# A change to a kernel

A Trainium2 kernel in Tile. Each change is traced through the code before it is run; then its result is given, and at the end why.

## The inputs

From the reference program:

~~~python
kernel_name = 'mk_recurrent_d1_jaxref_r2_0768df'
_drawn_inputs = setup_inputs
def setup_inputs(seed: int=0):
    np.random.seed(seed)
    _w = jnp.asarray
    def _L0_attn_setup():
        import jax, jax.numpy as jnp
        import numpy as np
        B, T, D, R = (8, 1024, 1024, 4)
        key = jax.random.key(seed)
        ks = jax.random.split(key, 9)
        u = jax.random.normal(ks[0], (B, T, D), dtype=jnp.float32)
        a = 3.0 + 0.2 * jax.random.uniform(ks[1], (D,), dtype=jnp.float32)
        b = 0.02 * jax.random.normal(ks[2], (D,), dtype=jnp.float32)
        c = 0.02 * jax.random.normal(ks[3], (D,), dtype=jnp.float32)
        d = 0.02 * jax.random.normal(ks[4], (D,), dtype=jnp.float32)
        gate_w = jax.random.normal(ks[5], (D, D), dtype=jnp.float32) / np.float32(np.sqrt(D))
        gate_b = jnp.zeros((D,), dtype=jnp.float32)
        d_lr_u = 0.02 * jax.random.normal(ks[6], (D, R), dtype=jnp.float32)
        d_lr_v = 0.02 * jax.random.normal(ks[7], (R, D), dtype=jnp.float32)
        return {'u': u, 'a': a, 'b': b, 'c': c, 'd': d, 'gate_w': gate_w, 'gate_b': gate_b, 'd_lr_u': d_lr_u, 'd_lr_v': d_lr_v}
    _L0_attn_in = _L0_attn_setup()
    def _L0_ffn_setup():
        import jax, jax.numpy as jnp
        import numpy as np
        TOP_K = 2
        key = jax.random.key(seed)
        ks = jax.random.split(key, 5)
        B, S, D, INTER, E = (4, 1024, 1024, 1024, 8)
        x = jax.random.normal(ks[0], (B, S, D), dtype=jnp.float32)
        w1 = jax.random.normal(ks[1], (INTER, D), dtype=jnp.float32) * (1.0 / np.sqrt(D))
        w3 = jax.random.normal(ks[2], (INTER, INTER), dtype=jnp.float32) * (1.0 / np.sqrt(INTER))
        w2 = jax.random.normal(ks[3], (D, INTER), dtype=jnp.float32) * (1.0 / np.sqrt(INTER))
        wr = jax.random.normal(ks[4], (E, D), dtype=jnp.float32) * (1.0 / np.sqrt(D))
        return {'x': x, 'w1': w1, 'w3': w3, 'w2': w2, 'wr': wr}
    _L0_ffn_in = _L0_ffn_setup()
    _d = {'L0_attn_u': _L0_attn_in['u'], 'L0_attn_a': _L0_attn_in['a'], 'L0_attn_b': _L0_attn_in['b'], 'L0_attn_c': _L0_attn_in['c'], 'L0_attn_d': _L0_attn_in['d'], 'L0_attn_gate_w': _L0_attn_in['gate_w'], 'L0_attn_gate_b': _L0_attn_in['gate_b'], 'L0_attn_d_lr_u': _L0_attn_in['d_lr_u'], 'L0_attn_d_lr_v': _L0_attn_in['d_lr_v'], 'L0_ffn_w1': _L0_ffn_in['w1'], 'L0_ffn_w3': _L0_ffn_in['w3'], 'L0_ffn_w2': _L0_ffn_in['w2'], 'L0_ffn_wr': _L0_ffn_in['wr']}
    _x0 = _d['L0_attn_u']
    _d['L0_attn_u'] = jax.random.normal(jax.random.fold_in(jax.random.key(seed), 1), (4, 1024, 1024), dtype=_x0.dtype)
    del _x0
    return _d
def setup_inputs(seed=0):
    import zlib
    import numpy as np
    out = dict(_drawn_inputs(seed))
    spreads = {'L0_attn_gate_b': (0.0, 0.8)}
    factors = {'L0_attn_a': 8.0,
     'L0_attn_b': 8.0,
     'L0_attn_c': 8.0,
     'L0_attn_gate_w': 4.385,
     'L0_attn_d_lr_u': 8.0,
     'L0_attn_d_lr_v': 8.0,
     'L0_ffn_w1': 7.842,
     'L0_ffn_w3': 2.955,
     'L0_ffn_wr': 8.0}
    for name, (base, spread) in spreads.items():
        noise = np.random.default_rng([zlib.crc32(name.encode()), seed]).standard_normal(out[name].shape)
        drawn = base * np.exp(spread * noise) if base else spread * noise
        out[name] = jnp.asarray(drawn.astype(out[name].dtype))
    for name, factor in factors.items():
        out[name] = (out[name] * factor).astype(out[name].dtype)
    return out
~~~

## The kernel

This version passes the check below.

~~~python
import heapq
from collections import deque
from contextlib import ExitStack
import concourse.bass as bass
import concourse.tile as tile
from concourse import mybir
from concourse.masks import make_identity
from concourse._compat import with_exitstack
F32 = mybir.dt.float32
I32 = mybir.dt.int32
U32 = mybir.dt.uint32
AF = mybir.ActivationFunctionType
ALU = mybir.AluOpType
AX = mybir.AxisListType
P = 128
Q = 256
SB = 4 * Q
@with_exitstack
def kernel_body(
    ctx: ExitStack,
    tc: tile.TileContext,
    x: bass.AP,
    xT: bass.AP,
    vecs: bass.AP,
    gw: bass.AP,
    lr_u: bass.AP,
    lr_v: bass.AP,
    w1: bass.AP,
    w3: bass.AP,
    w2: bass.AP,
    wr: bass.AP,
    out: bass.AP,
    T: int,
):
    NTOK, D = x.shape
    KD = D // P
    CG = wr.shape[2]
    E = 8
    R = lr_u.shape[2]
    NS = NTOK // SB
    H = 512
    NT = SB // P
    EPS = 1e-5
    HB = ((0, 0), (0, 1), (1, 0), (1, 1))
    class Pinned:
        def __init__(self, engine):
            self.engine = engine
        def __getattr__(self, name):
            f = getattr(self.engine, name)
            def call(*args, **kwargs):
                r = f(*args, **kwargs)
                tc.keep_in_program_order(r)
                return r
            return call
    nc = tc.nc
    pe, dve, act, pool, sync = (
        Pinned(e) for e in (nc.tensor, nc.vector, nc.scalar, nc.gpsimd, nc.sync)
    )
    const = ctx.enter_context(tc.tile_pool(name="const", bufs=1))
    sp = ctx.enter_context(tc.tile_pool(name="sp", bufs=1))
    cp = ctx.enter_context(tc.tile_pool(name="cp", bufs=2))
    dramp = ctx.enter_context(tc.tile_pool(name="dramp", bufs=1, space=bass.MemoryType.DRAM))
    ps_x = ctx.enter_context(tc.tile_pool(name="ps_x", bufs=2, space=bass.MemoryType.PSUM))
    ps_z = ctx.enter_context(tc.tile_pool(name="ps_z", bufs=2, space=bass.MemoryType.PSUM))
    ps_y = ctx.enter_context(tc.tile_pool(name="ps_y", bufs=1, space=bass.MemoryType.PSUM))
    ps_sm = ctx.enter_context(tc.tile_pool(name="ps_sm", bufs=1, space=bass.MemoryType.PSUM))
    ps_acc = ctx.enter_context(tc.tile_pool(name="ps_acc", bufs=1, space=bass.MemoryType.PSUM))
    class Held:
        def __init__(self, home, uses):
            self.home, self.uses = home, uses
            self.tile = home.popleft()
        def __getitem__(self, key):
            return self.tile[key]
        def drop(self):
            assert self.uses > 0
            self.uses -= 1
            if self.uses == 0:
                self.home.append(self.tile)
    NB, NQ = 20, 18
    IDLE = 14
    blocks = deque(
        const.tile([P, 4, 2 * Q], F32, tag=f"b{i}", name=f"b{i}") for i in range(NB)
    )
    quarters = deque(
        const.tile([P, 2 * Q], F32, tag=f"q{i}", name=f"q{i}") for i in range(NQ)
    )
    def block(uses=1):
        return Held(blocks, uses)
    def quarter(uses=1):
        return Held(quarters, uses)
    ident = const.tile([P, P], F32, tag="ident", name="ident")
    make_identity(nc, ident)
    ones = const.tile([P, P], F32, tag="ones", name="ones")
    pool.memset(ones, 1.0)
    eps = const.tile([P, 1], F32, tag="eps", name="eps")
    pool.memset(eps, EPS)
    x_first = block()
    for n in range(2):
        for t, queue in ((0, sync), (1, act)):
            queue.dma_start(
                x_first[:, 2 * t + n, :], x[t * P : (t + 1) * P, n * H : (n + 1) * H]
            )
    root = const.tile([P, 1], F32, tag="root", name="root")
    act.activation(root, eps, AF.Sqrt)
    sel = const.tile([P, CG], F32, tag="sel", name="sel")
    nc.gpsimd.memset(sel, 0.0)
    ids_i = const.tile([P, E], I32, tag="ids_i", name="ids_i")
    nc.gpsimd.iota(ids_i, pattern=[[1, E]], base=0, channel_multiplier=0)
    ids = const.tile([P, E], F32, tag="ids", name="ids")
    dve.tensor_reduce(
        sel[:, 0:E], ident.rearrange("p (g e) -> p e g", e=CG)[:, 0:E, :], AX.X, ALU.add
    )
    dve.tensor_copy(ids, ids_i)
    wr_sb = const.tile([P, KD, CG], F32, tag="wr", name="wr_sb")
    vec_sb = const.tile([P, 5, KD], F32, tag="vec", name="vec_sb")
    lru_sb = const.tile([P, KD, R], F32, tag="lru", name="lru_sb")
    lrv_sb = const.tile([P, KD, R], F32, tag="lrv", name="lrv_sb")
    usum = const.tile([P, KD, T // H], F32, tag="usum", name="usum")
    ug8 = const.tile([P, KD, E], F32, tag="ug8", name="ug8")
    y = const.tile([P, KD, CG], F32, tag="y", name="y")
    pool.memset(y, 0.0)
    acc = ps_acc.tile([P, H], F32, tag="acc", name="acc")
    todo = []
    seq = [0]
    def at(place, f, *args):
        seq[0] += 1
        heapq.heappush(todo, (place, seq[0], f, args))
    def run_todo(place):
        while todo and todo[0][0] <= place:
            p, _, f, args = heapq.heappop(todo)
            g = f(*args)
            if hasattr(g, "__next__"):
                resume(p, g)
    def resume(p, g):
        step = next(g, None)
        if step is not None:
            at(p + step, resume, p + step, g)
    order = {"u": (1, 2, 5, 6, 7, 4, 3), "m": (1, 5, 6, 2, 7, 4, 3)}
    line = []
    PLAIN_M = (2, 7)
    PLAIN_G = (1, 2)
    for i in order["u"]:
        line += [("u", 0, i, i == 1), ("g", 0, i, i in PLAIN_G)]
    line += [("m", 0, i, i in PLAIN_M) for i in order["m"]]
    for sb in range(1, NS):
        line += [("u", sb, i, False) for i in order["u"]]
        line += [("m", sb, i, False) for i in order["m"]]
    start = {}
    END = 0
    for kind, sb, i, plain in line:
        start[kind, sb, i] = END if kind != "g" else start["u", sb, i] + 3
        END += 8 if plain else 7
    xn = {}
    gates = {}
    def load_xn(sb, I, J, uses):
        t = block(uses)
        sync.dma_start(t.tile, xT[sb, I, J])
        xn[sb, I, J] = t
    def scales(o, v, sd, w):
        r0 = sp.tile([P, w], F32, tag=f"r{w}", name="r0")
        dve.reciprocal(r0, sd)
        e = sp.tile([P, w], F32, tag=f"e{w}", name="e")
        dve.scalar_tensor_tensor(e, r0, -0.5, r0, ALU.mult, ALU.mult)
        dve.tensor_mul(e, e, v)
        dve.scalar_tensor_tensor(o, e, 1.5, r0, ALU.add, ALU.mult)
    def part(t, a):
        return t[:, 2 * a : 2 * a + 2, :].rearrange("p b (k n) -> p (b k) n", n=Q)
    bc0 = {}
    def stats0(I, a, xb, lag):
        mv = sp.tile([P, 2, 2], F32, tag="mv", name=f"mv_{I}{a}")
        for tt in range(2):
            xt = xb[:, 2 * tt : 2 * tt + 2, :]
            bn = sp.tile([P, 2, nc.vector.BN_STATS_DIM], F32, tag=f"bn{tt}", name=f"bn_{I}{a}{tt}")
            for n in range(2):
                dve.bn_stats(bn[:, n, :], xt[:, n, :])
            dve.bn_aggr(mv[:, tt, :], bn)
        xb.drop()
        sd = sp.tile([P, 2], F32, tag="sd2", name=f"sd_{I}{a}")
        act.activation(sd, mv[:, :, 1], AF.Sqrt, bias=eps)
        dg = quarter()
        def diagonals(s, w):
            for tt in range(2):
                dve.tensor_scalar(
                    dg[:, (2 * s + tt) * P : (2 * s + tt + 1) * P],
                    ident,
                    w[:, tt : tt + 1],
                    None,
                    ALU.mult,
                )
        diagonals(0, mv[:, :, 0])
        v = sp.tile([P, 2], F32, tag="v2", name=f"v_{I}{a}")
        dve.tensor_scalar(v, mv[:, :, 1], EPS, None, ALU.add)
        rs = sp.tile([P, 2], F32, tag="rs", name=f"rs_{I}{a}")
        scales(rs, v, sd, 2)
        diagonals(1, rs)
        if (I, a) == (1, 1):
            bc = ps_sm.tile([P, 2, Q], F32, tag="sm", name="bc_11")
        elif (I, a) == (1, 0):
            bc = ps_y.tile([P, 2, Q], F32, tag="Y", name="bc_10")
        else:
            bc = acc.rearrange("p (s n) -> p s n", s=2)
        yield lag
        for s in range(2):
            pe.matmul(
                bc[:, s, :],
                ones,
                dg[:, s * Q : (s + 1) * Q],
                start=True,
                stop=True,
                skip_group_check=True,
            )
        dg.drop()
        bc0[I, a] = [bc[:, s, :] for s in range(2)]
    def norm0(I, a, J):
        p = part(xn[0, I, J], a)
        for s, op in ((0, ALU.subtract), (1, ALU.mult)):
            row = bc0[I, a][s].unsqueeze(1).to_broadcast([P, 4, Q])
            dve.tensor_tensor(p, p, row, op)
    def warm(n):
        for _ in range(n):
            pe.matmul(idle, ones, ident, start=True, stop=True, skip_group_check=True)
    def first_tokens():
        mv = sp.tile([P, 2, 2], F32, tag="mv", name="mv_00")
        bn = [
            sp.tile([P, 2, nc.vector.BN_STATS_DIM], F32, tag=f"bn{t}", name=f"bn_00{t}")
            for t in range(2)
        ]
        for n in range(2):
            for t in range(2):
                dve.bn_stats(bn[t][:, n, :], x_first[:, 2 * t + n, :])
        for t in range(2):
            dve.bn_aggr(mv[:, t, :], bn[t])
        x_first.drop()
        sd = sp.tile([P, 2], F32, tag="sd2", name="sd_00")
        act.activation(sd, mv[:, :, 1], AF.Sqrt, bias=eps)
        dg = quarter()
        rows = [
            ps_acc.tile([P, Q], F32, tag="rows", name="mean_00"),
            ps_sm.tile([P, Q], F32, tag="sm", name="scale_00"),
        ]
        bc0[0, 0] = rows
        def spread(s, w):
            d = dg[:, s * Q : (s + 1) * Q]
            for t in range(2):
                dve.tensor_scalar(
                    d[:, t * P : (t + 1) * P], ident, w[:, t : t + 1], None, ALU.mult
                )
            pe.matmul(rows[s], ones, d, start=True, stop=True, skip_group_check=True)
        spread(0, mv[:, :, 0])
        warm(2)
        v = sp.tile([P, 2], F32, tag="v2", name="v_00")
        dve.tensor_scalar(v, mv[:, :, 1], EPS, None, ALU.add)
        rs = sp.tile([P, 2], F32, tag="rs", name="rs_00")
        scales(rs, v, sd, 2)
        spread(1, rs)
        dg.drop()
        warm(3)
        p = part(xn[0, 0, 0], 0)
        def on(lo, hi, s, op):
            row = rows[s].unsqueeze(1).to_broadcast([P, hi - lo, Q])
            dve.tensor_tensor(p[:, lo:hi, :], p[:, lo:hi, :], row, op)
        on(0, 2, 0, ALU.subtract)
        on(0, 1, 1, ALU.mult)
        on(1, 2, 1, ALU.mult)
        on(2, 4, 0, ALU.subtract)
        on(2, 4, 1, ALU.mult)
    def stats(sb, bcs):
        sums = sp.tile([P, NT], F32, tag="sums", name=f"sums_{sb}")
        sq = sp.tile([P, NT], F32, tag="sq", name=f"sq_{sb}")
        st = sp.tile([P, 2, NT], F32, tag="st", name=f"st_{sb}")
        for n in range(NT // 2):
            xb = block()
            row = sb * SB + n * 2 * P
            sync.dma_start(
                xb.tile.rearrange("p (t h) d -> p t (h d)", t=2),
                x[row : row + 2 * P, :].rearrange("(t p) d -> p t d", p=P),
            )
            at(here[0] + 5, squares, xb, 2 * n, sums, sq, st)
            yield 9 if sb == 1 else 6
        yield 9
        v = sp.tile([P, NT], F32, tag="v8", name=f"v_{sb}")
        dve.tensor_scalar(v, sq, 1.0 / D, EPS, ALU.mult, ALU.add)
        sd = sp.tile([P, NT], F32, tag="sd8", name=f"sd_{sb}")
        act.activation(sd, v, AF.Sqrt)
        scales(st[:, 1, :], v, sd, NT)
        ts = ps_sm.tile([2 * NT, P], F32, tag="sm", name=f"ts_{sb}")
        yield 5
        pe.transpose(ts, st.rearrange("p s t -> p (s t)"), ident)
        stT = sp.tile([2 * NT, P], F32, tag="stT", name=f"stT_{sb}")
        yield 1
        dve.tensor_copy(stT, ts)
        flat = dramp.tile([2 * NT, P], F32, tag=f"flat_{sb}", name=f"flat_{sb}")
        yield 0.5
        sync.dma_start(flat, stT)
        bcs[sb] = flat
    def squares(xb, t0, sums, sq, st):
        xt = [xb[:, 2 * t : 2 * t + 2, :].rearrange("p h d -> p (h d)") for t in range(2)]
        for t in range(2):
            act.activation(xt[t], xt[t], AF.Identity, accum_out=sums[:, t0 + t : t0 + t + 1])
            yield 1
        yield 2
        dve.tensor_scalar(
            st[:, 0, t0 : t0 + 2], sums[:, t0 : t0 + 2], -1.0 / D, None, ALU.mult
        )
        yield 1
        for t in range(2):
            act.activation(
                xt[t],
                xt[t],
                AF.Square,
                bias=st[:, 0, t0 + t : t0 + t + 1],
                accum_out=sq[:, t0 + t : t0 + t + 1],
            )
            yield 1
        xb.drop()
    def norm(sb, bcs):
        flat = bcs[sb].rearrange("(o s i t) p -> o s i (t p)", o=1, s=2, i=4)
        held = {}
        def load(n):
            held[n] = quarter()
            sync.dma_start(
                held[n].tile.rearrange("p (s n) -> p s n", s=2),
                flat[:, :, n, :].to_broadcast([P, 2, Q]),
            )
        load(0)
        for I in range(2):
            for a in range(2):
                n = 2 * I + a
                if n < 3:
                    load(n + 1)
                yield 1.5
                bc = ps_acc.tile([P, 2, Q], F32, tag="rows", name=f"bc_{sb}{n}")
                act.copy(bc.rearrange("p s n -> p (s n)"), held[n].tile)
                held[n].drop()
                for J in range(2):
                    p = part(xn[sb, I, J], a)
                    for s, op in ((0, ALU.add), (1, ALU.mult)):
                        yield norm_step[sb]
                        row = bc[:, s : s + 1, :].to_broadcast([P, 4, Q])
                        dve.tensor_tensor(p, p, row, op)
    norm_step = {1: 1.6, 2: 1.9, 3: 1.9}
    def route(sb):
        plT = ps_sm.tile([P, Q], F32, tag="sm", name=f"plT_{sb}")
        for k in range(KD):
            J, b, kt = k // 4, k // 2 % 2, k % 2
            for g in range(4):
                I, a = g // 2, g % 2
                pe.matmul(
                    plT[g * CG : (g + 1) * CG, :],
                    wr_sb[:, k, :],
                    xn[sb, I, J][:, 2 * a + b, kt * Q : (kt + 1) * Q],
                    start=(k == 0),
                    stop=(k == KD - 1),
                )
        for IJ in HB:
            xn[(sb,) + IJ].drop()
        lgT = sp.tile([P, Q], F32, tag="lgT", name=f"lgT_{sb}")
        dve.tensor_copy(lgT, plT)
        yield 2
        pl = ps_sm.tile([P, 2, P], F32, tag="sm", name=f"pl_{sb}")
        for h in range(2):
            pe.transpose(pl[:, h, :], lgT[:, h * P : (h + 1) * P], ident)
        yield 1
        N8 = 8
        lg = sp.tile([P, N8, E], F32, tag="lg", name=f"lg_{sb}")
        for h in range(2):
            dve.tensor_copy(
                lg.rearrange("p (g h) e -> p g h e", h=2)[:, :, h, :],
                pl[:, h, :].rearrange("p (g e) -> p g e", e=CG)[:, :, 0:E],
            )
        mx = sp.tile([P, N8, 8], F32, tag="mx", name=f"mx_{sb}")
        ix = sp.tile([P, N8, 8], U32, tag="ix", name=f"ix_{sb}")
        for t in range(N8):
            dve.max(mx[:, t, :], lg[:, t, :])
            dve.max_index(ix[:, t, :], mx[:, t, :], lg[:, t, :])
            if t % 2:
                yield 1
        ixf = sp.tile([P, N8, 2], F32, tag="ixf", name=f"ixf_{sb}")
        dve.tensor_copy(ixf, ix[:, :, 0:2])
        df = sp.tile([P, N8], F32, tag="df", name=f"df_{sb}")
        dve.tensor_sub(df, mx[:, :, 0], mx[:, :, 1])
        yield 1
        g = sp.tile([P, 2, N8], F32, tag="g", name=f"g_{sb}")
        act.activation(g[:, 0, :], df, AF.Sigmoid)
        act.activation(g[:, 1, :], df, AF.Sigmoid, scale=-1.0)
        oh = sp.tile([P, 2, N8, E], F32, tag="oh", name=f"oh_{sb}")
        c = cp.tile([P, N8, CG], F32, tag="C", name=f"C_{sb}")
        pool.memset(c, 0.0)
        for j in range(2):
            dve.tensor_tensor(
                oh[:, j],
                ids.unsqueeze(1).to_broadcast([P, N8, E]),
                ixf[:, :, j : j + 1].to_broadcast([P, N8, E]),
                ALU.is_equal,
            )
            yield 1
            dve.tensor_mul(
                oh[:, j], oh[:, j], g[:, j, :].unsqueeze(2).to_broadcast([P, N8, E])
            )
            yield 1
        dve.tensor_add(c[:, :, 0:E], oh[:, 0], oh[:, 1])
        gates[sb] = c
    raw = {1: (0, 0), 2: (1, 0), 3: (1, 1)}
    weights = {"w1": w1, "gw": gw, "w3": w3}
    kept = {}
    op_t = {}
    op_ts = {}
    T_OF = ((1, 0, None), (3, None, 0), (3, 1, None), (2, None, 1))
    T_AT = (1, 2, 4, 6)
    def load_w(name, KN, uses):
        t = block(uses)
        sync.dma_start(t.tile, weights[name][KN])
        return t
    def t_sum(o, t, s, j):
        p, q, e = T_OF[j]
        pool.tensor_tensor(o.tile, t[:, p], t[:, q] if q is not None else s[e].tile, ALU.subtract)
    def keep_quarter(name, i, j, o):
        d = dramp.tile([P, 2 * Q], F32, tag=f"{name}_{i}_{j}", name=f"{name}_{i}_{j}")
        sync.dma_start(d, o.tile)
        kept[name, i, j] = d
        o.drop()
    def keep_block(name, i, t):
        d = dramp.tile([P, 4, 2 * Q], F32, tag=f"{name}_T{i}", name=f"{name}_T{i}")
        sync.dma_start(d, t.tile)
        kept[name, i] = d
        t.drop()
    def fresh_sums(kind, i, t, keep):
        name = {"u": "w1", "g": "gw", "m": "w3"}[kind]
        s = []
        for j in range(4):
            o = quarter(1 + (j < 2) + keep)
            t_sum(o, t, s, j)
            s.append(o)
            if j in (1, 3):
                s[(j - 1) // 2 if j == 1 else 1].drop()
            op_ts[kind, 0, i, j] = o
            if keep:
                at(start[kind, 0, i] + 2 * T_AT[j], keep_quarter, name, i, j, o)
            if j < 3:
                yield (T_AT[j + 1] - T_AT[j]) * 2
        t.drop()
    def sub(eng, out, p, q, n=4, step=0.5):
        for h in range(0, 4, 4 // n):
            eng.tensor_tensor(
                out[:, h : h + 4 // n], p[:, h : h + 4 // n], q[:, h : h + 4 // n], ALU.subtract
            )
            yield step
    spare = [0]
    def spare_bank():
        spare[0] += 1
        return acc if spare[0] % 2 else ps_acc.tile([P, H], F32, tag="rows", name="spare")
    def with_bank(out, p, q):
        def copy(j):
            ps = spare_bank()
            act.copy(ps, q[:, j])
            return ps
        ps = copy(0)
        yield 0.5
        for j in range(4):
            ahead = copy(j + 1) if j < 3 else None
            dve.tensor_tensor(out[:, j], p[:, j], ps, ALU.subtract)
            ps = ahead
            yield 0.5
    def late_sums(name, i):
        t = block()
        sync.dma_start(t.tile, weights[name][raw[i]] if i in raw else kept[name, i])
        yield 5
        s = []
        for j in range(4):
            o = quarter(1 + (j < 2))
            t_sum(o, t, s, j)
            s.append(o)
            if j in (1, 3):
                s[j // 2].drop()
            yield 2.5
            keep_quarter(name, i, j, o)
        t.drop()
    def load_kept(kind, sb, i):
        name = {"u": "w1", "m": "w3"}[kind]
        t = block()
        sync.dma_start(t.tile, weights[name][raw[i]] if i in raw else kept[name, i])
        op_t[kind, sb, i] = t
    def load_kept_sum(kind, sb, i, j):
        o = quarter()
        sync.dma_start(o.tile, kept[{"u": "w1", "m": "w3"}[kind], i, j])
        op_ts[kind, sb, i, j] = o
    def first_weights(kind, name, b1):
        keep = name == "w1"
        def S(i):
            return start[kind, 0, i]
        b = {1: b1}
        def load(key, KN, uses):
            b[key] = load_w(name, KN, uses)
        def one():
            op_t[kind, 0, 1] = b[1]
        def two():
            op_t[kind, 0, 2] = b[2]
        def five():
            yield from sub(pool, b[5], b[5], b[1])
            b[1].drop()
            op_t[kind, 0, 5] = b[5]
            if keep:
                keep_block(name, 5, b[5])
        def six():
            yield from with_bank(b[6], b[6], b[5])
            b[5].drop()
            op_t[kind, 0, 6] = b[6]
            if keep:
                keep_block(name, 6, b[6])
        def seven():
            yield from sub(pool, b[7], b[6], b[7])
            b[6].drop()
            op_t[kind, 0, 7] = b[7]
            if keep:
                keep_block(name, 7, b[7])
        def four():
            yield from with_bank(b[4], b[4], b[6])
            b[6].drop()
            op_t[kind, 0, 4] = b[4]
            if keep:
                keep_block(name, 4, b[4])
        def three():
            op_t[kind, 0, 3] = b[3]
        off = 0 if kind == "u" else 1
        one()
        at(-20 + off, lambda: load(2, (1, 0), 2))
        at(-19, two)
        at(-12 + off, lambda: load(5, (0, 1), 3 + keep))
        at(S(5) - 13, five)
        at(2 + off, lambda: load(6, (1, 1), 4 + keep))
        at(S(6) - 16, six)
        at(S(6) - 3 + off, lambda: load(7, (0, 0), 2 + keep))
        at(S(7) - 12, seven)
        at(S(6) + 8 + off, lambda: load(4, (1, 0), 2 + keep))
        at(S(4) - 14, four)
        at(S(3) - 14, lambda: load(3, (1, 1), 2))
        at(S(3) - 13, three)
        for i in order["u"][1:]:
            if kind == "g" and i in PLAIN_G:
                at(S(i) - 4, lambda i=i: op_t[kind, 0, i].drop())
                continue
            at(
                S(i) + 2 - (11 if i == 2 else 6),
                lambda i=i: fresh_sums(kind, i, op_t[kind, 0, i], keep),
            )
    def first_w3():
        def S(i):
            return start["m", 0, i]
        b = {}
        def load(key, KN, uses):
            b[key] = load_w("w3", KN, uses)
        def take(i, p=None, q=None):
            if p is not None:
                yield from sub(pool if i in (7, 4) else dve, b[i], b[p], b[q], 4, 1)
                (b[p] if i == q else b[q]).drop()
                keep_block("w3", i, b[i])
            op_t["m", 0, i] = b[i]
        for place, i, KN, uses in (
            (S(1) - 28, 1, (0, 0), 3),
            (S(1) - 27, 5, (0, 1), 4),
            (S(1) - 20, 6, (1, 1), 5),
            (S(2) - 14, 2, (1, 0), 2),
            (S(2) - 8, 7, (0, 0), 3),
            (S(7) - 10, 4, (1, 0), 3),
            (S(3) - 14, 3, (1, 1), 2),
        ):
            at(place, load, i, KN, uses)
        at(S(1) - 22, take, 1)
        at(S(1) - 18, take, 5, 5, 1)
        at(S(1) - 10, take, 6, 6, 5)
        at(S(2) - 8, take, 2)
        at(S(2) - 2, take, 7, 6, 7)
        at(S(7) - 3, take, 4, 4, 6)
        at(S(3) - 8, take, 3)
        for i in order["m"]:
            if i in PLAIN_M:
                at(S(i) - 4, lambda i=i: op_t["m", 0, i].drop())
                continue
            at(
                S(i) + 2 - {1: 16, 5: 12, 6: 10}.get(i, 6),
                lambda i=i: fresh_sums("m", i, op_t["m", 0, i], True),
            )
    S_OF = {
        1: (0, 0),
        2: (0, 1),
        4: (1, 1),
        5: "s1",
        6: "s2",
        3: "s4",
        7: "s3",
    }
    left = {}
    left_q = {}
    A_AT = (1, 2, 4, 5)
    def s_engine(kind, sb):
        return pool if kind == "u" and sb > 0 else dve
    def s1(kind, sb, n):
        eng = s_engine(kind, sb)
        a21, a22 = left[kind, sb, (1, 0)], left[kind, sb, (1, 1)]
        o = block(1 + n)
        for q in (3, 0, 1, 2):
            eng.tensor_tensor(o[:, q], a21[:, q], a22[:, q], ALU.add)
            if q == 0:
                yield 0.5
        a21.drop()
        a22.drop()
        left[kind, sb, "s1"] = o
    def s2(kind, sb, n):
        eng = s_engine(kind, sb)
        p, a11 = left[kind, sb, "s1"], left[kind, sb, (0, 0)]
        o = block(2 * n)
        for q in (2, 3, 0, 1):
            eng.tensor_tensor(o[:, q], p[:, q], a11[:, q], ALU.subtract)
            if q == 3:
                yield 0.5
        p.drop()
        a11.drop()
        left[kind, sb, "s2"] = o
    def s4(kind, sb, n):
        eng = s_engine(kind, sb)
        o, a12 = left[kind, sb, "s2"], left[kind, sb, (0, 1)]
        for q in (2, 3, 0, 1):
            eng.tensor_tensor(o[:, q], a12[:, q], o[:, q], ALU.subtract)
            yield 0.5
        a12.drop()
        left[kind, sb, "s4"] = o
    def s3(kind, sb, n):
        eng = s_engine(kind, sb)
        a11, a21 = left[kind, sb, (0, 0)], left[kind, sb, (1, 0)]
        o = block(n)
        for q in (2, 3, 0, 1):
            eng.tensor_tensor(o[:, q], a11[:, q], a21[:, q], ALU.subtract)
            yield 0.5
        a11.drop()
        a21.drop()
        left[kind, sb, "s3"] = o
    def left_sums(kind, sb, i, n):
        a = left[kind, sb, S_OF[i]]
        s = []
        for j in range(4):
            o = quarter(n + (1, 1, 0, 0)[j])
            if j == 0:
                pool.tensor_tensor(o.tile, a[:, 2], a[:, 3], ALU.add)
            elif j == 1:
                pool.tensor_tensor(o.tile, s[0].tile, a[:, 0], ALU.subtract)
                s[0].drop()
            elif j == 2:
                pool.tensor_tensor(o.tile, a[:, 0], a[:, 2], ALU.subtract)
            else:
                pool.tensor_tensor(o.tile, a[:, 1], s[1].tile, ALU.subtract)
                s[1].drop()
            s.append(o)
            left_q[kind, sb, i, j] = o
            if j < 3:
                yield 2 * (A_AT[j + 1] - A_AT[j])
    def small(ps, A, B, start, stop, rows_first):
        for mt in range(2):
            for kt in range(2):
                w, m = (A, B) if rows_first else (B, A)
                pe.matmul(
                    ps[:, mt * Q : (mt + 1) * Q],
                    w[:, kt * Q + mt * P : kt * Q + (mt + 1) * P],
                    m[:, kt * Q : (kt + 1) * Q],
                    start=(start and mt == 0 and kt == 0),
                    stop=(stop and mt == 1 and kt == 1),
                    skip_group_check=True,
                )
    tiles = {}
    class Half:
        def __init__(self, kind, sb, i, plain):
            self.kind, self.sb, self.i, self.plain = kind, sb, i, plain
            self.tag = f"{kind}{sb}_{i}"
            self.rows_first = kind == "m"
        def begin(self):
            kind, sb, i = self.kind, self.sb, self.i
            src = kind if kind != "g" else "u"
            self.A = left[src, sb, S_OF[i]]
            self.src = src
            self.t = op_t[kind, sb, i]
            self.X = ps_x.tile([P, 2 * Q], F32, tag="X", name=f"X_{self.tag}")
            self.Z = ps_z.tile([P, 2 * Q], F32, tag="Z", name=f"Z_{self.tag}")
            self.prev, self.dst = targets(kind, sb, i)
        def first(self, q, ps):
            if self.prev is None:
                act.copy(self.dst[:, q], ps)
            else:
                dve.tensor_add(self.dst[:, q], ps, self.prev[:, q])
            if self.plain:
                self.whole(q)
        def more(self, q, ps):
            dve.tensor_add(self.dst[:, q], ps, self.dst[:, q])
            self.whole(q)
        def whole(self, q):
            whole(self.kind, self.sb, self.i, q)
        def step(self, n):
            if n == 0:
                self.begin()
            A, t = self.A, self.t
            ts = [op_ts.get((self.kind, self.sb, self.i, j)) for j in range(4)]
            s = [left_q.get((self.src, self.sb, self.i, j)) for j in range(4)]
            def go(ps, a, b, start, stop):
                small(ps, a, b, start, stop, self.rows_first)
            if self.plain:
                q = ((0, 1, 2, 3) if self.i == 1 else (0, 3, 1, 2))[n // 2]
                ps = self.X if n // 2 % 2 == 0 else self.Z
                go(ps, A[:, q // 2 * 2 + n % 2], t[:, n % 2 * 2 + q % 2], n % 2 == 0, n % 2 == 1)
                if n % 2:
                    self.first(q, ps)
            elif n == 0:
                go(self.X, A[:, 0], t[:, 0], True, False)
                self.first(0, self.X)
            elif n == 1:
                go(self.Z, s[0].tile, ts[0].tile, True, False)
                self.first(3, self.Z)
                s[0].drop()
                ts[0].drop()
            elif n == 2:
                go(self.X, s[1].tile, ts[1].tile, False, False)
                self.first(1, self.X)
                s[1].drop()
                ts[1].drop()
            elif n == 3:
                Y = ps_y.tile([P, 2 * Q], F32, tag="Y", name=f"Y_{self.tag}")
                go(Y, A[:, 1], t[:, 2], True, True)
                self.more(0, Y)
            elif n == 4:
                go(self.X, s[2].tile, ts[2].tile, False, False)
                self.more(3, self.X)
                s[2].drop()
                ts[2].drop()
            elif n == 5:
                go(self.Z, s[3].tile, t[:, 3], False, True)
                self.more(1, self.Z)
                s[3].drop()
            elif n == 6:
                go(self.X, A[:, 3], ts[3].tile, False, True)
                self.first(2, self.X)
                self.whole(2)
                ts[3].drop()
            if n == (7 if self.plain else 6):
                self.A.drop()
                t.drop()
    def targets(kind, sb, i):
        T = tiles
        k = (kind, sb)
        uses = {"u": {"c11": 3, "c12": 2, "c21": 2, "c22": 2}}.get(kind, {})
        def new(name):
            T[k + (name,)] = block(uses.get(name, 1))
            return T[k + (name,)]
        early2 = order["u" if kind == "g" else kind].index(2) < order[
            "u" if kind == "g" else kind
        ].index(6)
        if i == 1:
            return None, new("c21" if early2 else "c11")
        if i == 5:
            return None, new("c22")
        if i == 2:
            if early2:
                return T[k + ("c21",)], new("c11")
            return T[k + ("c11",)], T[k + ("c11",)]
        if i == 6:
            c12 = new("c12")
            if early2:
                return T[k + ("c21",)], T[k + ("c21",)]
            return T[k + ("c11",)], new("c21")
        if i == 3:
            return T[k + ("c12",)], T[k + ("c12",)]
        return T[k + ("c21",)], T[k + ("c21",)]
    def whole(kind, sb, i, q):
        k = (kind, sb)
        if i == 6:
            c12, c21, c22 = (tiles[k + (n,)] for n in ("c12", "c21", "c22"))
            dve.tensor_add(c12[:, q], c22[:, q], c21[:, q])
        elif i == 7:
            c21, c22 = (tiles[k + (n,)] for n in ("c21", "c22"))
            dve.tensor_add(c22[:, q], c22[:, q], c21[:, q])
            done(kind, sb, 1, 1, q, c22)
        elif i == 2:
            done(kind, sb, 0, 0, q, tiles[k + ("c11",)])
        elif i == 4:
            done(kind, sb, 1, 0, q, tiles[k + ("c21",)])
        elif i == 3:
            done(kind, sb, 0, 1, q, tiles[k + ("c12",)])
    here = [0]
    def done(kind, sb, I, J, q, c):
        if kind == "u":
            act.activation(c[:, q], c[:, q], AF.Silu)
            if q == 2:
                left["m", sb, (I, J)] = c
        elif kind == "m":
            act.activation(c[:, q], c[:, q], AF.Silu)
            if q == 2:
                h2[I, J] = c
                if sb < NS - 1 and (I, 1 - J) in h2:
                    at(here[0] + 6, scatter, sb, [(I, 0), (I, 1)])
                    if I == 0:
                        at(here[0] + 6, route, sb + 1)
        elif q == 2:
            at(here[0] + 1, gated, sb, I, J, c)
    h2 = {}
    def scatter(sb, blocks):
        for n in range(4):
            a, mt = n // 2, n % 2
            for I, J in blocks:
                g = 2 * J + n % 2
                pe.matmul(
                    acc[g * CG : (g + 1) * CG, :],
                    gates[sb][:, I * 4 + n, :],
                    h2[I, J][:, 2 * a : 2 * a + 2, mt * Q : (mt + 1) * Q],
                    start=(not scattered and n < 2),
                    stop=(sb == NS - 1 and (I, J) in ((1, 1), (1, 0)) and n >= 2),
                )
        for IJ in blocks:
            h2.pop(IJ).drop()
        scattered.append(blocks)
    scattered = []
    def gated(sb, I, J, c):
        xb = xn[sb, I, J]
        for b in range(2):
            for mt in range(2):
                m = J * 4 + b * 2 + mt
                def piece(t):
                    return t.tile.rearrange("p (a b) (m n) -> p a b m n", b=2, n=Q)[:, :, b, mt, :]
                ps = spare_bank().rearrange("p (a n) -> p a n", a=2)
                act.activation(ps, piece(c), AF.Sigmoid, bias=vec_sb[:, 4, m : m + 1])
                yield 2
                dve.scalar_tensor_tensor(
                    piece(c),
                    ps,
                    1.0,
                    piece(xb),
                    ALU.mult,
                    ALU.mult,
                    accum_out=usum[:, m, sb * 2 + I : sb * 2 + I + 1],
                )
                yield 0.5
        if sb == 0 and I == 0:
            yield 0.5
            act.copy(
                ug8[:, J * 4 : J * 4 + 4, :].rearrange("p (b m) e -> p b m e", b=2),
                c.tile.rearrange("p (a b) (m n) -> p a b m n", b=2, n=Q)[:, 0, :, :, 0:E],
            )
        xb.drop()
        c.drop()
    def recurrence():
        av, bv, cv, dv = (vec_sb[:, i, :] for i in range(4))
        um = const.tile([P, KD], F32, tag="um", name="um")
        dve.tensor_reduce(um, usum, AX.X, ALU.add)
        dve.tensor_scalar(um, um, 1.0 / T, None, ALU.mult)
        uv = const.tile([P, KD, R], F32, tag="uv", name="uv")
        dve.tensor_mul(uv, lru_sb, um.unsqueeze(2).to_broadcast([P, KD, R]))
        part_r = const.tile([P, R], F32, tag="part_r", name="part_r")
        dve.tensor_reduce(part_r, uv.rearrange("p k r -> p r k"), AX.X, ALU.add)
        yield 12
        pr = ps_sm.tile([P, R], F32, tag="sm", name="pr")
        pe.matmul(pr, ones, part_r, start=True, stop=True)
        yield 1.5
        rk = const.tile([P, R], F32, tag="rk", name="rk")
        dve.tensor_copy(rk, pr)
        yield 1
        dve.tensor_mul(uv, lrv_sb, rk.unsqueeze(1).to_broadcast([P, KD, R]))
        pd = const.tile([P, KD], F32, tag="pd", name="pd")
        dve.tensor_reduce(pd, uv, AX.X, ALU.add)
        deff = const.tile([P, KD], F32, tag="deff", name="deff")
        dve.scalar_tensor_tensor(deff, pd, 1.0 / max(1.0, float(R)), dv, ALU.mult, ALU.add)
        aa = const.tile([P, KD], F32, tag="aa", name="aa")
        act.activation(aa, av, AF.Tanh)
        yield 1
        first = const.tile([P, KD], F32, tag="first", name="first")
        dve.tensor_scalar(first, aa, 1e-6, None, ALU.max)
        dve.reciprocal(first, first)
        dve.tensor_mul(first, first, aa)
        def along(v):
            return v.unsqueeze(2).to_broadcast([P, KD, E])
        yield 1
        bu = const.tile([P, KD, E], F32, tag="bu", name="bu")
        dve.tensor_mul(bu, ug8, along(bv))
        dve.tensor_mul(bu[:, :, 0], bu[:, :, 0], first)
        yield 1
        aab = const.tile([P, KD, E], F32, tag="aab", name="aab")
        dve.tensor_copy(aab, along(aa))
        s = const.tile([P, KD, E], F32, tag="s", name="s")
        for k in range(KD):
            if k % 2 == 0:
                yield 1
            dve.tensor_tensor_scan(s[:, k, :], aab[:, k, :], bu[:, k, :], 0.0, ALU.mult, ALU.add)
        yield 1
        dve.tensor_mul(s, s, along(cv))
        yield 1
        dve.tensor_mul(y[:, :, 0:E], ug8, along(deff))
        yield 1
        dve.tensor_add(y[:, :, 0:E], y[:, :, 0:E], s)
    x0 = {}
    def load_x0(I, a, n=2):
        xb = block()
        row = I * H + a * 2 * P
        w = 2 * D // n
        for h in range(n):
            t, c = h * w // D, h * w % D
            sync.dma_start(
                xb.tile.rearrange("p h d -> p (h d)")[:, h * w : (h + 1) * w],
                x[row + t * P : row + (t + 1) * P, c : c + w],
            )
        x0[I, a] = xb
    def consts():
        sync.dma_start(wr_sb, wr)
        sync.dma_start(vec_sb, vecs)
        sync.dma_start(lru_sb, lr_u)
        sync.dma_start(lrv_sb, lr_v)
    def copy_rows(n):
        lo = max(n * 2 * P, E)
        sync.dma_start(out[lo : (n + 1) * 2 * P, :], x[lo : (n + 1) * 2 * P, :])
    USES = {(0, 0): 4, (0, 1): 3, (1, 0): 3, (1, 1): 3}
    G = {(0, 0): 2, (0, 1): 2, (1, 0): 1, (1, 1): 2}
    idle = ps_y.tile([P, P], F32, tag="Y", name="idle")
    warm(IDLE)
    first = block(USES[0, 0] + G[0, 0])
    xn[0, 0, 0] = first
    first_b = {"w1": block(2), "gw": block(2)}
    def first_half(name, b):
        sync.dma_start(first_b[name][:, b::2, :], weights[name][0, 0][:, b::2, :])
    sync.dma_start(first[:, 0, :], xT[0, 0, 0, :, 0, :])
    first_half("w1", 0)
    sync.dma_start(first[:, 1, :], xT[0, 0, 0, :, 1, :])
    first_half("gw", 0)
    first_half("w1", 1)
    load_x0(0, 1)
    first_half("gw", 1)
    sync.dma_start(first[:, 2:4, :], xT[0, 0, 0, :, 2:4, :])
    first_weights("u", "w1", first_b["w1"])
    first_weights("g", "gw", first_b["gw"])
    at(-27, load_x0, 1, 0)
    at(-26, load_x0, 1, 1)
    at(-25, load_xn, 0, 0, 1, USES[0, 1] + G[0, 1])
    at(-16, load_xn, 0, 1, 0, USES[1, 0] + G[1, 0])
    at(-15, load_xn, 0, 1, 1, USES[1, 1] + G[1, 1])
    at(-10, first_tokens)
    at(-8, lambda: stats0(0, 1, x0[0, 1], 12.4))
    at(4.6, lambda: stats0(1, 0, x0[1, 0], 4.800000000000001))
    at(4.5, norm0, 0, 1, 0)
    at(8, lambda: stats0(1, 1, x0[1, 1], 6))
    at(6, norm0, 0, 0, 1)
    at(9, norm0, 0, 1, 1)
    at(10, norm0, 1, 0, 0)
    at(12, norm0, 1, 0, 1)
    at(15, norm0, 1, 1, 0)
    at(18, norm0, 1, 1, 1)
    at(26, consts)
    for IJ in HB:
        at(0, lambda IJ=IJ: left.__setitem__(("u", 0, IJ), xn[(0,) + IJ]))
    halves = []
    for kind, sb, i, plain in line:
        h = Half(kind, sb, i, plain)
        halves.append(h)
        S = start[kind, sb, i]
        n = 2 if sb == 0 and kind == "u" and i not in PLAIN_G else 1
        if kind != "g" and not plain:
            at(S + 2 - 8, left_sums, kind, sb, i, n)
        if kind != "g" and sb > 0:
            at(S - 10, load_kept, kind, sb, i)
            for j in range(4):
                at(S + 2 * T_AT[j] - 9, load_kept_sum, kind, sb, i, j)
    for sb in range(NS):
        n = 2 if sb == 0 else 1
        U = {i: start["u", sb, i] for i in range(1, 8)}
        at(U[5] - (12 if sb > 1 else 7), s1, "u", sb, n)
        at(U[5] - (9 if sb > 1 else 6), s2, "u", sb, n)
        at(U[7] - 10, s3, "u", sb, n)
        at(U[3] - (12 if sb == 0 else 8.6), s4, "u", sb, n)
        if sb == 0:
            at(U[5] + 2, route, sb)
        M = {i: start["m", sb, i] for i in range(1, 8)}
        at(M[5] - 8, s1, "m", sb, 1)
        at(M[5] - 4, s2, "m", sb, 1)
        at(M[7] - 12, s3, "m", sb, 1)
        at(M[3] - 12, s4, "m", sb, 1)
        if sb > 0:
            for r in range(6 if sb < NS - 1 else 4):
                at(U[1] + 14 * r, copy_rows, 6 * (sb - 1) + r)
        if sb + 1 < NS:
            bcs = {}
            at(M[1] - (46 if sb == 0 else 40), stats, sb + 1, bcs)
            for k, (I, J) in enumerate(HB):
                at(M[1] + (12 if sb == 0 else 4) + 3 * k, load_xn, sb + 1, I, J, USES[I, J])
            at(M[1] + (20 if sb == 0 else 8), norm, sb + 1, bcs)
            for IJ in HB:
                at(
                    M[1] + 26,
                    lambda sb=sb, IJ=IJ: left.__setitem__(
                        ("u", sb + 1, IJ), xn[(sb + 1,) + IJ]
                    ),
                )
    at(start["m", NS - 1, 1] - 6, recurrence)
    first_w3()
    at(start["m", 0, 1] + 14, late_sums, "w1", 1)
    for n, i in enumerate(PLAIN_M):
        at(start["u", 1, 1] + 4 + 14 * n, late_sums, "w3", i)
    w2_sb = {}
    def load_w2(n, h):
        t = block()
        sync.dma_start(t.tile, w2[n, :, 4 * h : 4 * h + 4, :])
        w2_sb[n, h] = t
    for n in range(2):
        for h in range(2):
            at(END - 20 + 2 * n + h, load_w2, n, h)
    fin = {}
    def rows():
        end = block()
        yR, xR = end[:, 0, 0:Q], end[:, 0, Q : 2 * Q]
        pool.memset(xR, 0.0)
        for w in range(4):
            sync.dma_start(xR[CG * w : CG * w + E, :], x[0:E, w * Q : (w + 1) * Q])
        yield 2
        ty = ps_sm.tile([P, 2, P], F32, tag="sm", name="ty")
        for j in range(2):
            for w in range(4):
                pe.matmul(
                    ty[CG * w : CG * (w + 1), j, :],
                    y[:, 2 * w + j, :],
                    ident,
                    start=True,
                    stop=True,
                    skip_group_check=True,
                )
        yield 1
        dve.tensor_copy(yR, ty.rearrange("e j p -> e (j p)"))
        accT = const.tile([P, KD, CG], F32, tag="accT", name="accT")
        pool.memset(accT, 0.0)
        fin.update(y=yR, x=xR, o=end[:, 1, 0:Q], accT=accT, half=end[:, 1, Q : Q + 4 * E])
        yield 20
        last = block()
        fin.update(accs=last[:, 0], accB=last[:, 1])
    def most():
        accs = fin["accs"]
        act.copy(accs[:, Q:H], acc[:, Q:H])
        dve.tensor_copy(accs[:, 0:Q], acc[:, 0:Q])
        yield 2
        tT = ps_sm.tile([P, 4, P], F32, tag="sm", name="tT")
        for k in range(4):
            pe.transpose(tT[:, k, :], accs[:, k * P : (k + 1) * P], ident)
        yield 1
        half = fin["half"] = fin["half"].rearrange("p (k e) -> p k e", e=E)
        for J, o in ((0, fin["accT"][:, 0:4, 0:E]), (1, half)):
            dve.tensor_copy(o, tT[:, :, 64 * J : 64 * J + E])
            dve.tensor_add(o, o, tT[:, :, 64 * J + CG : 64 * J + CG + E])
    def part_out(ks, start, stop):
        for k in ks:
            for w in range(4):
                pe.matmul(
                    fin["p"][w * CG : (w + 1) * CG, :],
                    fin["accT"][:, k, :],
                    w2_sb[w // 2, k // 4][:, k % 4, w % 2 * Q : (w % 2 + 1) * Q],
                    start=(start and k == ks[0]),
                    stop=(stop and k == ks[-1]),
                    skip_group_check=True,
                )
    def the_rest():
        accB = ps_acc.tile([P, H], F32, tag="rows", name="accB")
        accBs, accT, half = fin["accB"], fin["accT"], fin["half"]
        c = h2[0, 1]
        p = fin["p"] = ps_z.tile([P, Q], F32, tag="Z", name="pp")
        def last_block(b):
            for n in range(4):
                a, mt = n // 2, n % 2
                pe.matmul(
                    accB[n * CG : (n + 1) * CG, b * Q : (b + 1) * Q],
                    gates[NS - 1][:, n, :],
                    c[:, 2 * a + b, mt * Q : (mt + 1) * Q],
                    start=(b == 1),
                    stop=True,
                    skip_group_check=True,
                )
        last_block(1)
        dve.tensor_copy(accBs[:, Q:H], accB[:, Q:H])
        part_out(range(4), True, False)
        ta = ps_sm.tile([P, 4, E], F32, tag="sm", name="ta")
        for b in (1, 0):
            ks = slice(2 * b, 2 * b + 2)
            if b == 0:
                dve.tensor_copy(accBs[:, 0:Q], accB[:, 0:Q])
            for k in (2 * b, 2 * b + 1):
                pe.matmul(
                    ta[:, k, :],
                    accBs[:, k * P : (k + 1) * P],
                    sel[:, 0:E],
                    start=True,
                    stop=True,
                    skip_group_check=True,
                )
            if b == 1:
                last_block(0)
            dve.tensor_add(accT[:, 4 + 2 * b : 6 + 2 * b, 0:E], ta[:, ks, :], half[:, ks, :])
            part_out((4 + 2 * b, 5 + 2 * b), False, b == 0)
        o = fin["o"]
        act.activation(o, p, AF.Silu)
        dve.tensor_mul(o, o, fin["y"])
        dve.tensor_add(o, o, fin["x"])
        for w in range(4):
            (sync, act)[w % 2].dma_start(
                out[0:E, w * Q : (w + 1) * Q], o[CG * w : CG * w + E, :]
            )
    at(END - 24, rows)
    at(start["m", NS - 1, 7] + 15, scatter, NS - 1, [(0, 0), (1, 1)])
    at(END + 1.5, scatter, NS - 1, [(1, 0)])
    at(END + 1.6, most)
    at(END + 6, the_rest)
    steps = sorted(
        (start[kind, sb, i] + 2 * n, k, n)
        for k, (kind, sb, i, plain) in enumerate(line)
        for n in range(8 if plain else 7)
    )
    for place, k, n in steps:
        here[0] = place
        run_todo(place)
        halves[k].step(n)
    run_todo(10**9)
def kernel(
    L0_attn_u,
    L0_attn_a,
    L0_attn_b,
    L0_attn_c,
    L0_attn_d,
    L0_attn_gate_w,
    L0_attn_gate_b,
    L0_attn_d_lr_u,
    L0_attn_d_lr_v,
    L0_ffn_w1,
    L0_ffn_w3,
    L0_ffn_w2,
    L0_ffn_wr,
):
    import numpy as np
    import concourse.bacc as bacc
    from concourse.bass_utils import run_bass_kernel_spmd
    B, T, D = L0_attn_u.shape
    KD = D // P
    def contraction_first(w, cols):
        w = np.asarray(w)
        n = w.shape[0] // cols
        return np.ascontiguousarray(w.reshape(n, cols, w.shape[1] // P, P).transpose(0, 3, 2, 1))
    def blocks(w):
        w = np.asarray(w).reshape(2, 2, Q, 2, 2, 2, P)
        return np.ascontiguousarray(w.transpose(3, 0, 6, 4, 1, 5, 2)).reshape(2, 2, P, 4, 2 * Q)
    def token_blocks(x):
        x = np.asarray(x).reshape(-1, 2, 2, Q, 2, 2, 2, P)
        return np.ascontiguousarray(x.transpose(0, 1, 4, 7, 2, 5, 6, 3)).reshape(
            -1, 2, 2, P, 4, 2 * Q
        )
    vecs = [L0_attn_a, L0_attn_b, L0_attn_c, L0_attn_d, L0_attn_gate_b]
    R = L0_attn_d_lr_u.shape[1]
    arrays = {
        "x": np.ascontiguousarray(np.asarray(L0_attn_u).reshape(B * T, D)),
        "xT": token_blocks(L0_attn_u),
        "vecs": np.ascontiguousarray(
            np.stack([np.asarray(v).reshape(KD, P) for v in vecs]).transpose(2, 0, 1)
        ),
        "gw": blocks(L0_attn_gate_w),
        "lr_u": np.ascontiguousarray(
            np.asarray(L0_attn_d_lr_u).reshape(KD, P, R).transpose(1, 0, 2)
        ),
        "lr_v": np.ascontiguousarray(
            np.asarray(L0_attn_d_lr_v).reshape(R, KD, P).transpose(2, 1, 0)
        ),
        "w1": blocks(L0_ffn_w1),
        "w3": blocks(L0_ffn_w3),
        "w2": contraction_first(L0_ffn_w2, 512),
        "wr": np.pad(
            contraction_first(L0_ffn_wr, L0_ffn_wr.shape[0])[0], ((0, 0), (0, 0), (0, 24))
        ),
    }
    nc = bacc.Bacc("TRN2", target_bir_lowering=False, num_devices=1)
    args = {
        n: nc.dram_tensor(f"in_{n}", a.shape, mybir.dt.from_np(a.dtype), kind="ExternalInput").ap()
        for n, a in arrays.items()
    }
    out = nc.dram_tensor("out", (B * T, D), F32, kind="ExternalOutput").ap()
    with tile.TileContext(nc) as tc:
        kernel_body(tc, **args, out=out, T=T)
    r = run_bass_kernel_spmd(nc, [{f"in_{n}": a for n, a in arrays.items()}], core_ids=[0])
    return r.results[0]["out"].reshape(B, T, D)
~~~

## The check

Each version is built for the chip and then run in the instruction-level simulator with its race detector on. The run must end, and the outputs must be finite and agree with the reference within bounds. A version can fail by a data race, a semaphore race, a deadlock, NaN or inf, wrong values, a read of memory that it has not written, or a refusal by the build. The simulator fills memory that was never written with NaN and refuses most reads of bytes that still belong to an earlier tile. Tile gives a tile its slot at its first write; tiles of one tag take their slots in the order in which the code first writes them, while other ready work may be reordered; a deadlock over slots is found when the kernel is built. The race detector takes semaphore waits and drains, with what follows from them, as order. Queue order serves between TensorE's matmuls and transposes, except in the row-tile case below; on another engine it does not order a compute instruction's write after an earlier compute instruction's read, whatever the distance. It also counts as data races, when nothing orders them, two engines on one PSUM bank and 32-partition quadrant, reads included; two matmuls from different row tiles of one tiling mode into one bank and quadrant; and two Pool instructions in which different Q7 cores both read or both write the same 16 partitions, the cores being counted from each operand's start partition. A wait on an engine's compute instruction covers its earlier compute instructions. Most reads of SBUF or PSUM bytes last written under another tensor's name are refused, padding included.

## Change 1, to the kernel above

~~~diff
--- before.py
+++ after.py
@@ -449,16 +449,17 @@
     def spare_bank():
         spare[0] += 1
         return acc if spare[0] % 2 else ps_acc.tile([P, H], F32, tag="rows", name="spare")
-    def with_bank(out, p, q):
+    def with_bank(out, p, q, order=(0, 1, 2, 3), swap=False):
         def copy(j):
             ps = spare_bank()
             act.copy(ps, q[:, j])
             return ps
-        ps = copy(0)
+        ps = copy(order[0])
         yield 0.5
-        for j in range(4):
-            ahead = copy(j + 1) if j < 3 else None
-            dve.tensor_tensor(out[:, j], p[:, j], ps, ALU.subtract)
+        for n, j in enumerate(order):
+            ahead = copy(order[n + 1]) if n < 3 else None
+            a, b = (ps, p[:, j]) if swap else (p[:, j], ps)
+            dve.tensor_tensor(out[:, j], a, b, ALU.subtract)
             ps = ahead
             yield 0.5
     def late_sums(name, i):
@@ -619,18 +620,24 @@
     def s4(kind, sb, n):
         eng = s_engine(kind, sb)
         o, a12 = left[kind, sb, "s2"], left[kind, sb, (0, 1)]
-        for q in (2, 3, 0, 1):
-            eng.tensor_tensor(o[:, q], a12[:, q], o[:, q], ALU.subtract)
-            yield 0.5
+        if (kind, sb) == ("u", 0):
+            yield from with_bank(o, o, a12, (2, 3, 0, 1), True)
+        else:
+            for q in (2, 3, 0, 1):
+                eng.tensor_tensor(o[:, q], a12[:, q], o[:, q], ALU.subtract)
+                yield 0.5
         a12.drop()
         left[kind, sb, "s4"] = o
     def s3(kind, sb, n):
         eng = s_engine(kind, sb)
         a11, a21 = left[kind, sb, (0, 0)], left[kind, sb, (1, 0)]
         o = block(n)
-        for q in (2, 3, 0, 1):
-            eng.tensor_tensor(o[:, q], a11[:, q], a21[:, q], ALU.subtract)
-            yield 0.5
+        if (kind, sb) == ("u", 0):
+            yield from with_bank(o, a11, a21, (2, 3, 0, 1))
+        else:
+            for q in (2, 3, 0, 1):
+                eng.tensor_tensor(o[:, q], a11[:, q], a21[:, q], ALU.subtract)
+                yield 0.5
         a11.drop()
         a21.drop()
         left[kind, sb, "s3"] = o
~~~

### Trace

1. The hunks in order.
 - `with_bank` gains `order` and `swap`. It copies quarters of `q` into `spare_bank()` (either `acc`, or a new tile of tag `rows` in `ps_acc`, bufs=1). The old callers `six` and `four` keep the defaults.
 - `s4` for ("u", 0) becomes `with_bank(o, o, a12, (2, 3, 0, 1), True)`: ACT copies `a12` quarters to PSUM, then DVE subtracts `o`.
 - `s3` for ("u", 0) becomes `with_bank(o, a11, a21, (2, 3, 0, 1))`.

2. Defaults and operands. With `order=(0,1,2,3)` the loop issues copies 0, 1, 2, 3, each one before the subtraction of the previous quarter, exactly as before. With `swap`, `a, b = ps, o[:, j]` gives a12 − o, the old expression. Each DVE op has one PSUM input and writes SBUF in fp32, and the ACT write to PSUM is 4-byte. The Trainium skill's PSUM page allows one PSUM tensor input for VectorE. This closes.

3. Places for superblock 0. Costs are 8 when plain, else 7, and `g` starts at its `u` start + 3.
 - u1 0, g1 3, END 16. u2 16, g2 19, END 31. u5 31, g5 34, END 45. u6 45, g6 48, END 59. u7 59, g7 62, END 73. u4 73, g4 76, END 87. u3 87, g3 90, END 101.
 - `s3` is at U[7] − 10 = 49. `s4` is at U[3] − 12 = 75.
 - `six` runs at 29 (u) and 32 (g). `four` runs at 59 (u) and 62 (g).
 - `gated` is placed at `here[0] + 1` by the last quarter of a finished g output. g2, plain, n=7: place 33, so 34. g7, n=6: place 74, so 75. g4: 88, so 89. g3: 102, so 103.

4. Does `s3` at 49 overlap another user of the spare banks? Its four copies fall at 49, 49.5, 50, 50.5, and its last read is at 51. The `gated` of 34 has its pieces at 34, 36.5, 39, 41.5 with the last read at 43.5. `four` starts at 59. `bc0[0, 1]`, which lives in `acc`, is last used by `norm0(0, 1, 1)` at 9, and `scatter` begins only after the m outputs. Within `with_bank` alone the calls alternate, so the copy ahead goes to the other bank. `s3` closes clean.

5. Count of `spare_bank` calls before place 75: `six` u 4, `six` g 4, `gated` 4, `s3` 4, `four` u 4, `four` g 4, a total of 24. The `six` g calls (32, 32.5, 33, 33.5) end before the `gated` call at 34, so these users do not mix. Call 25 is odd and returns `acc`. Even calls return a new `rows` tile.

6. Does `s4` at 75 meet the `gated` of g7 at 75? Steps are sorted by place: 73 is u4 n=0, 74 is g7 n=6, 75 is u4 n=1. The step at 74 runs `self.whole(2)`, then `done`, then `at(here[0] + 1, gated, ...)`, which is 75. When `run_todo(75)` runs, both are in the heap. `s4` carries the smaller sequence number because it was placed during setup, so it goes first.

7. Issue order by hand from place 75:
 - 75, `s4`: `copy(2)`, call 25, `acc`. Resumes at 75.5.
 - 75, `gated`: call 26, a new `rows` tile (R26). ACT writes Sigmoid into it, then `yield 2`, so its reader comes at 77.
 - 75.5, `s4`: `copy(3)`, call 27, `acc`. Then DVE subtracts q=2 reading `acc`.
 - 76, `s4`: `copy(0)`, call 28, a new `rows` tile (R28). Then DVE subtracts q=3 reading `acc`.
 - 76.5, `s4`: `copy(1)`, call 29, `acc`. Then DVE subtracts q=0 reading R28.
 - 77: the rest of `s4`, and `gated`'s `scalar_tensor_tensor` reading R26.
 The 76.5 entry is popped before anything at 77, so DVE receives the read of R28 before the read of R26.

8. Values. At 75.5 the copy of a12[:, 3] goes into `acc` before the read that wants a12[:, 2]. `acc` is one tile, so its accesses are kept in code order: write 25, write 27, read. The q=2 quarter becomes a12[3] − s2[2], which is wrong data. It would be a finite but wrong left operand for half 3.

9. Slot of tag `rows`, `bufs=1`. R28 gets the one slot at its first write, ACT's `copy(0)`, only after R26 is released. R26 is released after all its accessors, the `gated` DVE read included. Could DVE run that read early? `dve` is `Pinned`, and every call goes through `tc.keep_in_program_order(r)`, so the subtraction of q=0 from R28 stays ahead of it. The cycle:
 - ACT `copy(0)` to R28 waits for the release of R26.
 - The release of R26 waits for `gated`'s `scalar_tensor_tensor`.
 - That op waits in DVE order behind the subtraction reading R28.
 - That subtraction waits for ACT `copy(0)`.
 No link depends on timing. ACT is pinned too, and its later copies stand behind the blocked one.

10. Did the earlier version hold this overlap? `gated` alone allocates its next piece only after its read, and the other `with_bank` users at 29, 32, 59 and 62 end before another call intervenes. The old `s4` at 75 used only SBUF on DVE and made no call to `spare_bank`. The interleaving is new with this change.

11. Remaining place: later `gated` runs at 89 and 103 stand alone. `s4` for other superblocks and for kind m keeps its old branch, so nothing more arises there.

12. Weighing. Two faults come from `s4` interleaving with `gated` at 75: wrong data through `acc`, and a slot cycle on `rows`. The slot cycle is certain and is found when the kernel is built, before any value is computed. The forecast is a deadlock.

Verdict before the run: it deadlocks (chance of passing: 3 in 100).

### Result

The version deadlocked.

~~~text
DeadlockException: Deadlock detected!
Tile spare_1022 (needed by I-1023, InstTensorCopy from kernel.py::51) is waiting for a slot of tag 'rows' of pool 'ps_acc' (bufs=1); all of that tag's slots are held by spare_1012.
If the tiles on a line above must be live at the same time, raise bufs= for their tag or give some of them another tag.
  line 1184, in kernel: with tile.TileContext(nc) as tc:
~~~

## Trying a fix

Step 9 found it: `spare_1022` is R28 and `I-1023`, an InstTensorCopy, is `copy(0)` of `s4`; `spare_1012` is R26, held by `gated`. Step 8's overwrite of `acc` has the same origin, so a repair must separate `s4` from `gated` at 75.

~~~diff
--- before.py
+++ after.py
@@ -974,5 +974,5 @@
         at(U[5] - (9 if sb > 1 else 6), s2, "u", sb, n)
         at(U[7] - 10, s3, "u", sb, n)
-        at(U[3] - (12 if sb == 0 else 8.6), s4, "u", sb, n)
+        at(U[3] - (16 if sb == 0 else 8.6), s4, "u", sb, n)
         if sb == 0:
             at(U[5] + 2, route, sb)
~~~

`s4` now starts at 71 and reads its last bank at 73: after `four` (last read 64), before `gated` at 75. Calls 25 to 28 finish before 29, curing the deadlock and the overwrite. The new risk, overwriting `s2` early, is covered: g6's last matmuls are issued at 60. `a12` still has `gated` to come, so block order is unchanged. Left sums for 3 start at 81. A pass is likely. Chance of passing: 92 in 100.

The patched version passed the check.

The run confirms that moving `s4` to 71 clears the deadlock and leaves values that pass; the patched version was not run on a chip. For the check, the patch cures the fault: no order is added and both conversions stay. Only the later start of `s4`, at 75, is given up. `spare_bank()` still lets interleaved users collide, and keeping their places apart is what prevents it.

## Why change 1 failed

With one slot and pinned engines, a tile's last read must not stand, in its engine's order, behind an instruction that waits for the next tile's first write. `gated` leaves two places between its Sigmoid write and its read, so while it holds the `rows` tile no second user may take another `rows` tile in that gap and put its own read first. The order on DVE comes from `tc.keep_in_program_order(r)`, and the message does not print it. In the original kernel `s4` called no spare bank.

On a chip. The build stops while the instructions are being ordered, so no program exists and nothing reaches a chip.

The trace in hindsight. The verdict before the run was right, and steps 7 and 9 decide it. One sentence of step 10 is false: the `with_bank` users "end before another call intervenes". `six` for g issues its last subtraction at 34, behind `gated`'s first call: `gated` was queued at 34 by the step at 33, before the resume at 33.5 queued that subtraction. For the same reason, "so these users do not mix" in step 5 holds for the calls alone, not for that last read. This is harmless, because call 8 is a `rows` tile, call 9 is `acc`, and `gated` takes its next `rows` tile only at 36.5.

The second fault, in step 8, rests on the code alone, since the build stopped before any value was computed. The patched version does not have it: from 71 to 73 `s4` is alone, and consecutive copies use different banks.

To carry over. When a change gives another generator a shared alternating scratch allocator with a one-slot tag, list every user's start and last-read places. Include callbacks placed relative to `here[0]`. Check that no user, the same one included, writes the shared tile between a user's write and its read. When the engines are pinned to program order, check also that no user takes a tile of the one-slot tag and puts its read ahead of the last read of the tile that holds the slot.
